# Two attention layers, two graph layers and a mixture-of-experts output

A Trainium2 kernel in raw Bass, and a series of changes to it. Each change is traced through the code, then its result is given.

The kernel runs two attention-plus-feed-forward layers on 1024 nodes of width 512, builds a 1024 by 1024 adjacency matrix from the edge list, runs two graph layers with it, and ends in a gated expert stage whose rows go to `out`. The five engines run separate programs: SP streams weights through `stage`, Pool splits them into high and low parts and adds bias rows, PE does the matmuls and transposes, ACT evacuates `psA`, and DVE evacuates `psV` and does the statistics and splits. `psA` and `psV` are rings of four banks, with `a_full`/`a_empty` and `v_full`/`v_empty` counting fills and releases, and the release counts start at `BANKS`. The adjacency stage uses `psV` banks 0 and 1 for accumulation and banks 2 and 3 for the turned result. All order between engines comes from semaphore counts, and the waits inside loops are computed from loop variables such as `L` and `g`.

## The inputs

The reference program's inputs, by name, type and shape:

~~~text
x: float32 [1024, 512]
src: int32 [17408]
dst: int32 [17408]
L0_gnn_W_rel1: float32 [512, 512]
L0_gnn_b_rel1: float32 [512]
L0_gnn_W_root1: float32 [512, 512]
L0_gnn_W_lin1: float32 [512, 512]
L0_gnn_b_lin1: float32 [512]
L0_gnn_W_rel2: float32 [512, 512]
L0_gnn_b_rel2: float32 [512]
L0_gnn_W_root2: float32 [512, 512]
L0_gnn_W_lin2: float32 [512, 512]
L0_gnn_b_lin2: float32 [512]
L0_mix_ln1_s: float32 [2, 512]
L0_mix_ln1_b: float32 [2, 512]
L0_mix_Wq: float32 [2, 512, 512]
L0_mix_bq: float32 [2, 512]
L0_mix_Wk: float32 [2, 512, 512]
L0_mix_bk: float32 [2, 512]
L0_mix_Wv: float32 [2, 512, 512]
L0_mix_bv: float32 [2, 512]
L0_mix_Wo: float32 [2, 512, 512]
L0_mix_bo: float32 [2, 512]
L0_mix_proj: float32 [2, 256, 64]
L0_mix_ln2_s: float32 [2, 512]
L0_mix_ln2_b: float32 [2, 512]
L0_mix_W1: float32 [2, 512, 2048]
L0_mix_b1: float32 [2, 2048]
L0_mix_W2: float32 [2, 2048, 512]
L0_mix_b2: float32 [2, 512]
L0_ffn_router_w: float32 [512, 8]
L0_ffn_w1: float32 [8, 512, 32]
L0_ffn_b1: float32 [8, 32]
L0_ffn_w2: float32 [8, 32, 512]
L0_ffn_b2: float32 [8, 512]
L0_ffn_gamma: float32 [8, 512]
L0_ffn_beta: float32 [8, 512]
~~~

## The kernel

This version passes the check below. Parts that the changes do not touch are left out, as marked.

~~~python
import concourse.bass as bass
from concourse import mybir
from contextlib import ExitStack
N, D, P = 1024, 512, 128
NT, KT = N // P, D // P
H = 2
NH, DH, M = 8, 64, 256
MT = M // P
E_TOT = 2 * 8192 + 1024
EC = E_TOT // P
EXP, EF = 8, 32
FC = 4
LAYERS = 2
EPS_LN, EPS_MOE, EPS_K = 1e-5, 1e-6, 1e-4
DN = float(DH) ** -0.25
SLOTS, PIECES = 4, 2
MIX_SLOTS = 4 + 2 * FC
GNN_SLOTS = 4
N_SLOTS = LAYERS * MIX_SLOTS + LAYERS * GNN_SLOTS
BANKS = 4
f32, f32r = mybir.dt.float32, mybir.dt.float32r
bf16, f16, i32, u32 = mybir.dt.bfloat16, mybir.dt.float16, mybir.dt.int32, mybir.dt.uint32
RMAX = bass.bass_isa.ReduceOp.max
ALU, ACT, AX = mybir.AluOpType, mybir.ActivationFunctionType, mybir.AxisListType
def numbered(names):
    return {name: i for i, name in enumerate(names)}
STEPS = NH // 2 * (NT // 2)
MIX_A = numbered(
# ... lines 29 to 49 left out
def ring_v_attention():
    for what, g in attention_order():
        if what == "ddk":
            yield from (("ddk", g, s, j) for s in range(NT // 2) for j in range(2))
        elif what != "ddq":
            yield from ((what, g, j) for j in range(2))
FFN_ORDER = [("f", 0), ("f", 1), ("g", 0), ("f", 2), ("g", 1), ("f", 3), ("g", 2), ("g", 3)]
MIX_V = numbered(
# ... lines 58 to 64 left out
NA, NV = len(MIX_A), len(MIX_V)
assert NA % BANKS == 0 and NV % BANKS == 0
MIX_SPLIT = numbered([n for n in MIX_A if n[0] in ("n1", "o", "n2", "f")])
NS = len(MIX_SPLIT)
MIX_W = numbered(["q", "k", "v", "o"] + [w for w in FFN_ORDER])
GNN_A = numbered([(w, h, m) for w in ("g", "l") for h in range(H) for m in range(KT)])
GNN_V = numbered([("p", t) for t in range(NT)])
def build(nc, x, ends_c, wstream, cols, rows, projt, gcols, b1col, small, w2, ident_c, headmask_c,
          repl_c, iota_c, iota8_c, out):
    ctx = ExitStack()
    with ctx:
        sem = lambda name: ctx.enter_context(nc.semaphore(name))
        sb = lambda name, shape, dt=f32: ctx.enter_context(nc.sbuf_tensor(name, shape, dt))
# ... lines 78 to 82 left out
        col_sb = sb("col_sb", [P, 40])
        gcol_sb = sb("gcol_sb", [P, LAYERS * 8])
        b1_sb = sb("b1_sb", [P, 2])
        ctx_sb = sb("ctx_sb", [P, 2, 2, MT, DH + 1])
# ... lines 87 to 100 left out
        KB = 1024
# ... lines 102 to 115 left out
        V = at("v_sb", [P, NT, NH // 2, 2 * (DH + 1)], f32, "v")
# ... lines 117 to 124 left out
        AT = at("adj_t", [P, NT, N], f32r, "q")
# ... lines 126 to 150 left out
        psA = ctx.enter_context(nc.psum_tensor("ps_a", [P, BANKS, 512], f32))
        psV = ctx.enter_context(nc.psum_tensor("ps_v", [P, BANKS, 512], f32))
        a_full, a_empty = sem("a_full"), sem("a_empty")
        v_full, v_empty = sem("v_full"), sem("v_empty")
        consts_in, x_in, par_in, ends_in = (sem(s) for s in
            ("consts_in", "x_in", "par_in", "ends_in"))
        w_in = [sem("w_in0"), sem("w_in1")]
        w_split = sem("w_split")
        staged, split = sem("staged"), sem("split")
        sq_ready = sem("sq_ready")
        normed = sem("normed")
        var_ready, eps_added, rstd_ready = sem("var_ready"), sem("eps_added"), sem("rstd_ready")
        kmax_ready, kall_ready, kbias_ready = sem("kmax_ready"), sem("kall_ready"), sem("kbias_ready")
        expk_done, expk_eps = sem("expk_done"), sem("expk_eps")
        qbias_ready = sem("qbias_ready")
        bias_added = sem("bias_added")
        v_chain = sem("v_chain")
        p_chain = sem("p_chain")
        hot_ready, hot_used = sem("hot_ready"), sem("hot_used")
        adj_full, adj_copied, adj_turned, adj_done = (sem(s) for s in
            ("adj_full", "adj_copied", "adj_turned", "adj_done"))
        gate_in, gate_exp = sem("gate_in"), sem("gate_exp")
        hots_ready, y_ready, stored = sem("hots_ready"), sem("y_ready"), sem("stored")
        rows_in, moe_in = sem("rows_in"), sem("moe_in")
        w_high, high, p_high = sem("w_high"), sem("high"), sem("p_high")
        held = sem("held")
        stats_done, x_normed, nkall_done = sem("stats_done"), sem("x_normed"), sem("nkall_done")
        qmax_done, rden_done, ends_done = sem("qmax_done"), sem("rden_done"), sem("ends_done")
        A_BASE, V_BASE, S_BASE = LAYERS * NA, LAYERS * NV, LAYERS * NS
        GA_T = A_BASE
        GA = GA_T + H * KT
        MA_T = GA + LAYERS * 16
        MA_H = MA_T + H * KT
        GV = V_BASE
        GV_X = GV + LAYERS * NT
        MV_L = GV_X + NT
        MV_O = MV_L + 1
        MV_R = MV_O + 6
        MV_Z = MV_R + 8
        MV_G = MV_Z + 2 * NT
        SP_T = S_BASE
        SP_G = SP_T + H * KT
        SP_M = SP_G + LAYERS * 16
        NORM_X, NORM_MIX = 0, 2 * NT
        NORM_G = LAYERS * NORM_MIX
        NORM_M = NORM_G + NT
        LN_MIX, LN_G, LN_M, LN_Y = 2, 2 + 4 * LAYERS, 4 + 4 * LAYERS, 6 + 4 * LAYERS
        W_GNN = LAYERS * MIX_SLOTS
        def free(i):
            return i + 1
        def done(i):
            return i + (1 + BANKS)
        def hold(engine):
            engine.sem_inc(held, 1)
        def nodes(t):
            return slice(t * P, (t + 1) * P)
        def half(h):
            return slice(h * 512, (h + 1) * 512)
        block = ctx.enter_context(nc.Block())
        @block.sync
        def _(sp):
            sp.dma_start(ident[:], ident_c).then_inc(consts_in, 16)
            sp.dma_start(headmask[:], headmask_c).then_inc(consts_in, 16)
            sp.dma_start(gcol_sb[:], gcols).then_inc(consts_in, 16)
            sp.dma_start(b1_sb[:], b1col).then_inc(consts_in, 16)
            sp.dma_start(iota8[:], iota8_c).then_inc(consts_in, 16)
            sp.dma_start(repl[:], repl_c).then_inc(consts_in, 16)
            for j in range(PIECES):
                sp.dma_start(stage[:, j, :], wstream[0, j]).then_inc(w_in[j], 16)
            with sp.Fori(1, N_SLOTS) as s:
                for j in range(PIECES):
                    sp.wait_ge(w_split, s * PIECES + (j - 1))
                    sp.dma_start(stage[:, j, :], wstream[s, j]).then_inc(w_in[j], 16)
            for t in range(NT):
                sp.wait_ge(v_empty, done(MV_G + 2 * NT + t))
                sp.dma_start(out[t * P:(t + 1) * P, :], Xm[:, t, :]).then_inc(stored, 16)
            sp.wait_ge(stored, 16 * NT)
        @block.tensor
        def _(pe):
            def mm3(ps, left, right, first, last):
                nc.tensor.matmul(ps, left[0], right[0], start=first, stop=False)
                nc.tensor.matmul(ps, left[0], right[1], start=False, stop=False)
                return nc.tensor.matmul(ps, left[1], right[0], start=False, stop=last)
            def part(tensors, k, columns):
                return tensors[0][:, k, columns], tensors[1][:, k, columns]
            def weight(slot, k, columns=slice(0, 512)):
                return Whi[:, slot, k, columns], Wlo[:, slot, k, columns]
            def bank_a(i, base=0):
                pe.wait_ge(a_empty, base + free(i))
                return psA[:, i % BANKS, :]
            def bank_v(i, base=0):
                pe.wait_ge(v_empty, base + free(i))
                return psV[:, i % BANKS, :]
            def turn(ps, sources, full):
                for n, source in enumerate(sources):
                    last = nc.tensor.transpose(ps[:, nodes(n)], source, ident[:])
                last.then_inc(full, 1)
            def into_t(w, right, m, h, ps):
                for k in range(KT):
                    last = mm3(ps, w(k, nodes(m)), part(right, k, half(h)), k == 0, k == KT - 1)
                return last
            def into_nat(w, left, t, ps):
                for k in range(KT):
                    last = mm3(ps, part(left, k, nodes(t)), w(k), k == 0, k == KT - 1)
                return last
            def slot_of(n):
                return lambda k, columns=slice(0, 512): weight(n, k, columns)
            pe.wait_ge(consts_in, 96)
            def mix_layer(L):
                a0, v0, s0 = L * NA, L * NV, L * NS
                def bank(ring, name):
                    return bank_a(MIX_A[name], a0) if ring == "a" else bank_v(MIX_V[name], v0)
                def written_a(name):
                    pe.wait_ge(a_empty, a0 + done(MIX_A[name]))
                def written_v(name):
                    pe.wait_ge(v_empty, v0 + done(MIX_V[name]))
                def weight_slot(name):
                    pe.wait_ge(w_split, L * (MIX_SLOTS * PIECES) + (MIX_W[name] + 1) * PIECES)
                    return slot_of(MIX_W[name] % SLOTS)
                def need_split(name):
                    pe.wait_ge(split, s0 + done(MIX_SPLIT[name]))
                def turn_normed(which):
                    for h in range(H):
                        pe.wait_ge(normed, L * NORM_MIX + (NT * (which - 1) + 4 * (h + 1)))
                        for k in range(KT):
                            turn(bank("a", (f"n{which}", h, k)), [nat[:, 4 * h + n, nodes(k)] for n in range(4)], a_full)
                turn_normed(1)
                def diag(w, m, h):
                    i = w * 8 + m * H + h
                    ps = bank("v", ("diag", w, m, h))
                    pe.wait_ge(sq_ready, L * 16 + (i + 1))
                    for n in range(4):
                        last = nc.tensor.matmul(ps[:, 2 * n:2 * n + 2], sq[:, i % 2, nodes(n)], headmask[:],
                                                start=True, stop=True)
                    last.then_inc(v_full, 1)
                behind = None
# ... lines 287 to 297 left out
                def scores(source, pair, s, banks, full):
                    for n in range(2):
                        for j in range(2):
                            head = slice(DH * j, DH * (j + 1))
                            last = nc.tensor.matmul(banks[j][:, M * n:M * (n + 1)],
                                                    source[head, pair, nodes(2 * s + n)], proj_sb[head, :],
                                                    start=True, stop=True)
                            if n == 1:
                                last.then_inc(full, 1)
                def ddk(pair):
                    for s in range(NT // 2):
                        scores(kT, pair, s, [bank("v", ("ddk", pair, s, j)) for j in range(2)], v_full)
# ... lines 310 to 354 left out
                for kind, c in FFN_ORDER:
# ... lines 356 to 361 left out
                    else:
                        need_split(("f", c, KT - 1, H - 1))
                        for t in range(NT):
                            into_nat(slot, fT[c % 2], t, bank("v", ("g", c, t))).then_inc(v_full, 1)
            with pe.Fori(0, LAYERS) as L:
                mix_layer(L)
            for h in range(H):
                pe.wait_ge(normed, NORM_G + 4 * (h + 1))
                for k in range(KT):
                    turn(bank_a(GA_T + h * KT + k), [xg[:, 4 * h + n, nodes(k)] for n in range(4)], a_full)
            pe.wait_ge(v_empty, done(V_BASE - 1))
            with pe.Fori(0, NT) as g:
                pe.wait_ge(hot_ready, g * EC + 1)
                pe.wait_ge(adj_copied, g)
                for s in range(2):
                    nc.tensor.matmul(psV[:, s, :], zeros[:], iota[:, half(s)], start=True, stop=False)
                with pe.Fori(0, EC // 2) as c:
                    for u in range(2):
                        pe.wait_ge(hot_ready, g * EC + c * 2 + (u + 1))
                        for s in range(2):
                            last = nc.tensor.matmul(psV[:, s, :], hot_dst[:, u, :], hot_src[:, u, half(s)],
                                                    start=False, stop=False)
                        last.then_inc(hot_used, 1)
                for s in range(2):
                    last = nc.tensor.matmul(psV[:, s, :], zeros[:], iota[:, half(s)], start=False, stop=True)
                last.then_inc(adj_full, 1)
                pe.wait_ge(adj_copied, g + 1)
                pe.wait_ge(adj_done, g * 2)
                for s in range(2):
                    turn(psV[:, 2 + s, :], [adj_nat[:, s, nodes(n)] for n in range(4)], adj_turned)
            pe.wait_ge(adj_done, 2 * NT)
            with pe.Fori(0, LAYERS) as L:
                w0 = L * (GNN_SLOTS * PIECES)
                pe.wait_ge(w_split, w0 + (W_GNN + 1) * PIECES)
                pe.wait_ge(split, L * 16 + done(SP_G - 1))
                for t in range(NT):
                    into_nat(slot_of(0), hT, t, bank_v(GV + t, L * NT)).then_inc(v_full, 1)
                pe.wait_ge(w_split, w0 + (W_GNN + 2) * PIECES)
                for h in range(H):
                    for m in range(KT):
                        ps = bank_a(GA + h * KT + m, L * 16)
                        for k in range(KT):
                            mm3(ps, weight(1, k, nodes(m)), part(hT, k, half(h)), k == 0, False)
                        pe.wait_ge(v_empty, L * NT + done(GV + NT - 1))
                        for t in range(NT):
                            for i in range(2):
                                last = nc.tensor.matmul(ps, Pr[i][:, t, nodes(m)], AT[:, t, half(h)],
                                                        start=False, stop=t == NT - 1 and i == 1)
                        last.then_inc(a_full, 1)
                pe.wait_ge(w_split, w0 + (W_GNN + 3) * PIECES)
                for h in range(H):
                    pe.wait_ge(split, L * 16 + done(SP_G + KT * (h + 1) - 1))
                    for m in range(KT):
                        into_t(slot_of(2), hT, m, h, bank_a(GA + 8 + h * KT + m, L * 16)).then_inc(a_full, 1)
            pe.wait_ge(y_ready, KT)
            for t in range(NT):
                turn(bank_v(GV_X + t), [hsum[:, k, nodes(t)] for k in range(KT)], v_full)
# ... lines 419 to 433 left out
            for m in range(2):
                for h in range(H):
# ... lines 436 to 438 left out
                    last.then_inc(a_full, 1)
            pe.wait_ge(hots_ready, 1)
            for q in range(3):
                for h in range(H):
# ... lines 443 to 448 left out
            for q in range(2):
                for m in range(2):
                    for h in range(H):
                        nc.tensor.matmul(bank_v(MV_R + 4 * q + 2 * m + h), repl[:, nodes(m)], hotT[q][:, half(h)],
                                         start=True, stop=True).then_inc(v_full, 1)
            for q in range(2):
                pe.wait_ge(v_empty, done(MV_R + 4 * q + 3))
                for t in range(NT):
                    ps = bank_v(MV_Z + q * NT + t)
                    for m in range(2):
                        nc.tensor.matmul(ps, hm[q][:, m, nodes(t)], w2_sb[:, m, :], start=m == 0, stop=False)
                    nc.tensor.matmul(ps, hotT[q][:, nodes(t)], small_sb[:, 0, :], start=False,
                                     stop=True).then_inc(v_full, 1)
            for q in range(3):
                for t in range(NT):
                    nc.tensor.matmul(bank_v(MV_G + q * NT + t), hotT[q][:, nodes(t)], small_sb[:, 1 + q // 2, :],
                                     start=True, stop=True).then_inc(v_full, 1)
        @block.scalar
        def _(act):
            act.sem_inc(a_empty, BANKS)
            for t in range(NT):
                act.dma_start(nat[:, t, :], x[t * P:(t + 1) * P, :]).then_inc(x_in, 16)
            def evacuate(i, n, base_a, base_s, func, own_wait=False, **how):
                act.wait_ge(a_full, base_a + (i + 1))
                act.wait_ge(split, base_s + free(n))
                if own_wait:
                    hold(act)
                nc.scalar.activation(work[:, n % 4, :], psA[:, i % BANKS, :], func, **how).then_inc(a_empty, 1)
            def mix_layer(L):
                a0, s0, v0 = L * NA, L * NS, L * NV
                act.wait_ge(a_empty, a0 + BANKS)
                act.wait_ge(bias_added, L * 2 * NT)
                act.wait_ge(v_empty, v0 + 1)
                act.dma_start(col_sb[:], cols[L]).then_inc(par_in, 16)
                act.dma_start(proj_sb[:], projt[L]).then_inc(par_in, 16)
                act.dma_start(rows_sb[:], rows[L].partition_broadcast(P)).then_inc(rows_in, 16)
                act.wait_ge(par_in, L * 32 + 32)
                def out(name, func, **how):
                    evacuate(MIX_A[name], MIX_SPLIT[name], a0, s0, func, **how)
                def column(n):
                    return col_sb[:, n:n + 1]
                for h in range(H):
                    for k in range(KT):
                        out(("n1", h, k), ACT.Identity, scale=column(k), bias=column(4 + k))
                for w, (name, dest) in enumerate((("q", qT), ("k", kT))):
                    for m in range(KT):
                        for h in range(H):
                            i, n = MIX_A[(name, m, h)], w * 8 + m * H + h
                            bias = column(8 + 4 * w + m)
                            act.wait_ge(a_full, a0 + (i + 1))
                            if n >= 2:
                                w2_, r = divmod(n - 2, 8)
                                act.wait_ge(v_full, v0 + (MIX_V[("diag", w2_, r // 2, r % 2)] + 1))
                            nc.scalar.activation(sq[:, n % 2, :], psA[:, i % BANKS, :], ACT.Square,
                                                 bias=bias).then_inc(sq_ready, 1)
                            nc.scalar.activation(dest[:, m, half(h)], psA[:, i % BANKS, :],
                                                 ACT.Identity, bias=bias).then_inc(a_empty, 1)
                def exp_k(pair, first, last):
                    act.wait_ge(kbias_ready, L * (NH // 2) + (pair + 1))
                    for n in range(first, last):
                        j, t = divmod(n, NT)
                        nc.scalar.activation(expk[:, j, t, :], expk[:, j, t, :], ACT.Exp, scale=DN,
                                             bias=kbias[:, pair, j, t:t + 1]).then_inc(expk_done, 1)
                exp_k(0, 0, 2 * NT)
                for g in range(STEPS):
                    pair, s = divmod(g, NT // 2)
                    for j in range(2):
                        i = MIX_A[("ddq", g, j)]
                        act.wait_ge(qbias_ready, L * 2 * STEPS + (2 * g + j + 1))
                        if g:
                            act.wait_ge(v_full, v0 + (MIX_V[("tr", g - 1, j)] + 1))
                        for n in range(2):
                            last = nc.scalar.activation(work[:, j, M * n:M * (n + 1)],
                                                        psA[:, i % BANKS, M * n:M * (n + 1)], ACT.Exp, scale=DN,
                                                        bias=qbias[:, g, j, n:n + 1])
                        last.then_inc(a_empty, 1)
                    if s and pair + 1 < NH // 2:
                        exp_k(pair + 1, (0, 6, 11)[s - 1], (6, 11, 16)[s - 1])
                for h in range(H):
                    for k in range(KT):
                        out(("o", h, k), ACT.Copy)
                for h in range(H):
                    for k in range(KT):
                        out(("n2", h, k), ACT.Identity, scale=column(16 + k), bias=column(20 + k))
                for c in range(FC):
                    for m in range(KT):
                        for h in range(H):
                            out(("f", c, m, h), ACT.Gelu_apprx_tanh, bias=column(24 + 4 * c + m))
            with act.Fori(0, LAYERS) as L:
                mix_layer(L)
            def gbias(L, n):
                return gcol_sb[:, bass.ds(L * 8 + n, 1)]
            act.wait_ge(v_empty, done(V_BASE - 1))
            act.wait_ge(bias_added, LAYERS * 2 * NT)
            for t in range(NT):
                act.dma_start(nat[:, t, :], x[t * P:(t + 1) * P, :]).then_inc(x_in, 16)
            act.dma_start(ends_i[:], ends_c).then_inc(ends_in, 16)
            act.dma_start(iota[:], iota_c.partition_broadcast(P)).then_inc(ends_in, 16)
            for n in range(H * KT):
                evacuate(GA_T + n, SP_T + n, 0, 0, ACT.Copy)
            with act.Fori(0, LAYERS) as L:
                for n in range(H * KT):
                    evacuate(GA + n, SP_G + n, L * 16, L * 16, ACT.Identity, True, bias=gbias(L, n % KT))
                for n in range(H * KT):
                    evacuate(GA + 8 + n, SP_G + 8 + n, L * 16, L * 16, ACT.Relu, True, bias=gbias(L, 4 + n % KT))
            act.wait_ge(v_full, MV_L)
            act.dma_start(small_sb[:], small).then_inc(moe_in, 16)
            act.dma_start(w2_sb[:], w2).then_inc(moe_in, 16)
            for n in range(H * KT):
                evacuate(MA_T + n, SP_M + n, 0, 0, ACT.Copy)
            for m in range(2):
                for h in range(H):
                    i = MA_H + 2 * m + h
                    act.wait_ge(a_full, i + 1)
                    nc.scalar.activation(h1[:, m, half(h)], psA[:, i % BANKS, :], ACT.Relu,
                                         bias=b1_sb[:, m:m + 1]).then_inc(a_empty, 1)
            act.wait_ge(gate_in, 1)
            nc.scalar.activation(gate[:, 1, :], gate[:, 0, :], ACT.Exp).then_inc(gate_exp, 1)
        @block.gpsimd
        def _(pool):
            nc.gpsimd.memset(nhalf[:], -0.5).then_inc(p_chain, 1)
            pool.wait_ge(p_chain, 1)
            def split_weight(s, slot):
                for j in range(PIECES):
                    whole = slice(2 * j, 2 * j + 2)
                    hi, lo = (w[:, slot, whole, :].rearrange("p a b -> p (a b)") for w in (Whi, Wlo))
                    pool.wait_ge(w_in[j], s * 16 + 16)
                    hold(pool)
                    nc.gpsimd.tensor_copy(hi, stage[:, j, :]).then_inc(w_high, 1)
                    pool.wait_ge(w_high, s * PIECES + (j + 1))
                    nc.gpsimd.tensor_tensor(lo, stage[:, j, :], hi.bitcast(f32), ALU.subtract).then_inc(w_split, 1)
            def inverse_deviation(base, n, columns, eps=EPS_LN):
                pool.wait_ge(var_ready, base + (n + 1))
                hold(pool)
                nc.gpsimd.tensor_scalar(vare[:, columns], mv[:, columns, 1], eps, None, ALU.add).then_inc(eps_added, 1)
                pool.wait_ge(eps_added, base + (n + 1))
                nc.gpsimd.tensor_tensor(rstd[:, columns], vare[:, columns], nhalf[:, columns], ALU.pow).then_inc(rstd_ready, 1)
            def both_halves(base, n, eps=EPS_LN):
                for h in range(H):
                    inverse_deviation(base, n + h, slice(4 * h, 4 * h + 4), eps)
            split_weight(0, 0)
            both_halves(0, 0)
            for n in range(1, 4):
                split_weight(n, n)
            def mix_layer(L):
                a0, v0 = L * NA, L * NV
                w_base = L * MIX_SLOTS
                def load(n, last_user):
                    ring, name = last_user
                    if ring == "a":
                        pool.wait_ge(a_full, a0 + (MIX_A[name] + 1))
                    else:
                        pool.wait_ge(v_full, v0 + (MIX_V[name] + 1))
                    split_weight(w_base + n, n % SLOTS)
                def add_row(r, ready):
                    pool.wait_ge(rows_in, L * 16 + 16)
                    pool.wait_ge(normed, L * NORM_MIX + ready)
                    for t in range(NT):
                        nc.gpsimd.tensor_tensor(Xm[:, t, :], Xm[:, t, :], rows_sb[:, r, :], ALU.add).then_inc(bias_added, 1)
                both_halves(L * 4, LN_MIX)
                add_row(1, NT)
                for pair in range(NH // 2):
                    pool.wait_ge(kmax_ready, L * (NH // 2) + (pair + 1))
                    hold(pool)
                    nc.gpsimd.partition_all_reduce(kall[:, pair, :], kmax1[:, pair, :], P, RMAX).then_inc(kall_ready, 1)
                    for j in range(2):
                        pool.wait_ge(expk_done, L * NH * NT + (2 * pair + j + 1) * NT)
                        hold(pool)
                        e = expk[:, j, :, :].rearrange("p t m -> p (t m)")
                        nc.gpsimd.tensor_scalar(e, e, EPS_K, None, ALU.add).then_inc(expk_eps, 1)
                    if pair < 3:
                        load(4 + pair, (("a", ("q", KT - 1, H - 1)), ("a", ("k", KT - 1, H - 1)), ("v", ("v", NT - 1)))[pair])
                both_halves(L * 4, LN_MIX + 2)
                add_row(2, 2 * NT)
                load(7, ("v", ("wo", NT - 1)))
                for n in range(8, 16):
                    kind, c = FFN_ORDER[n - 8]
                    load(n, ("a", ("f", c, KT - 1, H - 1)) if kind == "f" else ("v", ("g", c, NT - 1)))
            with pool.Fori(0, LAYERS) as L:
                mix_layer(L)
            both_halves(0, LN_G)
            for t in range(NT):
                pool.wait_ge(normed, NORM_G + NT)
                nc.gpsimd.tensor_tensor(Xm[:, t, :], Xm[:, t, :], nat[:, t, :], ALU.add).then_inc(bias_added, 1)
            pool.wait_ge(v_full, GV + NT)
            split_weight(W_GNN + 4, 0)
            pool.wait_ge(a_full, GA + 8)
            split_weight(W_GNN + 5, 1)
            pool.wait_ge(a_full, GA + 16)
            split_weight(W_GNN + 6, 2)
            split_weight(W_GNN + 7, 3)
# ... lines 640 to 643 left out
        def _(dve):
            dve.sem_inc(v_empty, BANKS)
            dve.sem_inc(split, BANKS)
            def statistics(source, columns):
                for t in columns:
                    last = nc.vector.bn_stats(stats[:, t % NT, :], source(t))
                last.then_inc(stats_done, 1)
            def aggregate(columns, count):
                dve.wait_ge(stats_done, count)
                hold(dve)
                for t in columns:
                    last = nc.vector.bn_aggr(mv[:, t, :], stats[:, t % NT, :])
                last.then_inc(var_ready, 1)
            def normalise(source, dest, sem_, base=0, n=0):
                for h in range(H):
                    tiles = range(4 * h, 4 * h + 4)
                    statistics(source, tiles)
                    aggregate(tiles, base + (n + h + 1))
                for h in range(H):
# ... lines 663 to 669 left out
            def split_block(n, base, hi, lo, after=None):
                dve.wait_ge(a_empty, after)
                nc.vector.tensor_copy(hi, work[:, n % 4, :]).then_inc(high, 1)
                dve.wait_ge(high, base + (n + 1))
                nc.vector.tensor_tensor(lo, work[:, n % 4, :], hi.bitcast(f32), ALU.subtract).then_inc(split, 1)
# ... lines 675 to 677 left out
            def mix_layer(L):
                a0, v0, s0 = L * NA, L * NV, L * NS
                def job(*name):
                    i = MIX_V[name]
                    dve.wait_ge(v_full, v0 + (i + 1))
                    return psV[:, i % BANKS, :]
                def split_t(name, tensors, k, h):
                    split_block(MIX_SPLIT[name], s0, tensors[0][:, k, half(h)], tensors[1][:, k, half(h)],
                                after=a0 + done(MIX_A[name]))
# ... lines 687 to 698 left out
                def ddk(pair):
                    for s in range(NT // 2):
                        for j in range(2):
                            ps = job("ddk", pair, s, j)
                            nc.vector.tensor_scalar(expk[:, j, 2 * s:2 * s + 2, :],
                                                    ps.rearrange("p (t m) -> p t m", m=M), 1.0, -3.0e38, ALU.mult, ALU.max,
                                                    accum_out=kmax[:, pair, j, s:s + 1]).then_inc(v_empty, 1)
                    dve.wait_ge(v_empty, v0 + done(MIX_V[("ddk", pair, NT // 2 - 1, 1)]))
                    nc.vector.tensor_reduce(kmax1[:, pair, :], kmax[:, pair, :, :], axis=AX.X,
                                            op=ALU.max).then_inc(kmax_ready, 1)
                def k_bias(pair):
                    dve.wait_ge(kall_ready, L * (NH // 2) + (pair + 1))
                    nc.vector.tensor_scalar(nkall[:, pair, :], kall[:, pair, :], -DN, None, ALU.mult).then_inc(nkall_done, 1)
                    dve.wait_ge(nkall_done, L * (NH // 2) + (pair + 1))
                    for j in range(2):
                        last = nc.vector.tensor_scalar(kbias[:, pair, j, :], ndiag[:, 1, :, 2 * pair + j],
                                                       nkall[:, pair, j:j + 1], None, ALU.add)
                    last.then_inc(kbias_ready, 1)
# ... lines 717 to 754 left out
                                                    ALU.mult).then_inc(v_empty, 1)
                    if what == "ddq" and s == 0 and pair + 1 < NH // 2:
                        k_bias(pair + 1)
                for h in range(H):
                    for k in range(KT):
                        split_t(("o", h, k), hT, k, h)
                def onto_residual(name, t):
                    ps = job(*name)
                    nc.vector.tensor_tensor(Xm[:, t, :], ps, Xm[:, t, :], ALU.add).then_inc(v_empty, 1)
                dve.wait_ge(bias_added, L * 2 * NT + NT)
                for t in range(NT):
                    onto_residual(("wo", t), t)
                dve.wait_ge(v_empty, v0 + done(MIX_V[("wo", NT - 1)]))
                normalise(lambda t: Xm[:, t, :], nat, normed, L * 4, LN_MIX + 2)
                for h in range(H):
                    for k in range(KT):
                        split_t(("n2", h, k), hT, k, h)
                dve.wait_ge(bias_added, L * 2 * NT + 2 * NT)
                for kind, c in FFN_ORDER:
                    if kind == "f":
                        for m in range(KT):
                            for h in range(H):
                                split_t(("f", c, m, h), fT[c % 2], m, h)
                    else:
                        if c:
                            dve.wait_ge(v_empty, v0 + done(MIX_V[("g", c - 1, NT - 1)]))
                        for t in range(NT):
                            onto_residual(("g", c, t), t)
            with dve.Fori(0, LAYERS) as L:
                mix_layer(L)
            dve.wait_ge(x_in, 2 * 16 * NT)
            dve.wait_ge(v_empty, done(V_BASE - 1))
            normalise(lambda t: nat[:, t, :], xg, normed, 0, LN_G)
            for n in range(H * KT):
                h, k = divmod(n, KT)
                split_block(SP_T + n, 0, hT[0][:, k, half(h)], hT[1][:, k, half(h)], after=done(GA_T + n))
            dve.wait_ge(ends_in, 32)
            nc.vector.tensor_copy(ends_f[:], ends_i[:]).then_inc(ends_done, 1)
            nc.vector.memset(zeros[:], 0.0).then_inc(ends_done, 1)
            dve.wait_ge(ends_done, 2)
            dve.sem_inc(hot_used, 2)
            with dve.Fori(0, NT) as g:
                with dve.Fori(0, EC // 2) as c:
                    for u in range(2):
                        dve.wait_ge(hot_used, g * EC + c * 2 + (u + 1))
                        edge = c * 2 + u
                        nc.vector.tensor_scalar(hot_dst[:, u, :], iota[:, bass.ts(g, P)], ends_f[:, 1, bass.ds(edge, 1)],
                                                None, ALU.is_equal)
                        nc.vector.tensor_scalar(hot_src[:, u, :], iota[:], ends_f[:, 0, bass.ds(edge, 1)],
                                                None, ALU.is_equal).then_inc(hot_ready, 1)
                dve.wait_ge(adj_full, g + 1)
                nc.vector.tensor_copy(adj_nat[:], psV[:, 0:2, :]).then_inc(adj_copied, 1)
                for s in range(2):
                    dve.wait_ge(adj_turned, g * 2 + (s + 1))
                    nc.vector.tensor_copy(AT[:, 4 * s:4 * s + 4, bass.ts(g, P)],
                                          psV[:, 2 + s, :].rearrange("p (a b) -> p a b", b=P)).then_inc(adj_done, 1)
            dve.wait_ge(bias_added, LAYERS * 2 * NT + NT)
            with dve.Fori(0, LAYERS) as L:
                for t in range(NT):
                    i = GV + t
                    dve.wait_ge(v_full, L * NT + (i + 1))
                    nc.vector.tensor_copy(Pr[0][:, t, :], psV[:, i % BANKS, :]).then_inc(p_high, 1)
                    dve.wait_ge(p_high, L * NT + (t + 1))
                    nc.vector.tensor_tensor(Pr[1][:, t, :], psV[:, i % BANKS, :], Pr[0][:, t, :].bitcast(f32),
                                            ALU.subtract).then_inc(v_empty, 1)
                for n in range(2 * H * KT):
                    stage_, h, m = n // 8, n // KT % H, n % KT
                    dve.wait_ge(a_full, L * 16 + (GA + 8 * stage_ + KT * h + KT))
                    split_block(SP_G + n, L * 16, hT[0][:, m, half(h)], hT[1][:, m, half(h)],
                                after=L * 16 + done(GA + n))
            dve.wait_ge(split, done(SP_M - 1))
            for k in range(KT):
                nc.vector.tensor_tensor(hsum[:, k, :], hT[0][:, k, :].bitcast(f32), hT[1][:, k, :].bitcast(f32),
                                        ALU.add).then_inc(y_ready, 1)
            for t in range(NT):
                i = GV_X + t
# ... lines 831 to 838 left out
            def then(instruction):
                steps[0] += 1
                instruction.then_inc(v_chain, 1)
                dve.wait_ge(v_chain, steps[0])
# ... lines 843 to 865 left out
            then(nc.vector.tensor_tensor(hot[:, 2, :, :], hot[:, 2, :, :], hotw[:], ALU.add))
            nc.vector.engine_nop().then_inc(hots_ready, 1)
            for q in range(3):
                for h in range(H):
# ... lines 870 to 904 left out
def kernel(**inputs):
# ... lines 906 to 912 left out
    def slot(w):
        return w.reshape(PIECES, 2, P, 512).transpose(0, 2, 1, 3).reshape(PIECES, P, 1024)
    def columns(v):
        return v.reshape(-1, P).T
    slots = []
    for l in range(LAYERS):
        slots += [slot(m(n)[l]) for n in ("Wq", "Wk", "Wv", "Wo")]
        for kind, c in FFN_ORDER:
# ... lines 921 to 929 left out
    data = {
# ... lines 931 to 933 left out
        "cols": np.stack([np.concatenate([columns(m(n)[l]) for n in ("ln1_s", "ln1_b", "bq", "bk", "ln2_s", "ln2_b", "b1")],
                                         axis=1) for l in range(LAYERS)]),
        "rows": np.stack([np.stack([m(n)[l] for n in ("bv", "bo", "b2")]) for l in range(LAYERS)]),
        "projt": np.stack([np.concatenate([m("proj")[l].T] * 2) for l in range(LAYERS)]),
# ... lines 938 to 945 left out
        "iota8_c": np.tile(np.arange(EXP, dtype=np.float32), (P, 1)),
# ... lines 947 to 949 left out
    aps = {n: nc.dram_tensor(n, v.shape, mybir.dt.from_np(v.dtype), kind="ExternalInput").ap() for n, v in data.items()}
    out = nc.dram_tensor("out", (N, D), f32, kind="ExternalOutput").ap()
# ... lines 952 to 955 left out
~~~

## The check

Each version is built for the chip and then run in the instruction-level simulator with its race detector on. The run must end, and the outputs must be finite and agree with the reference within bounds. A version can fail by a data race (a PSUM bank conflict among them), a semaphore race, a deadlock, NaN or inf, wrong values, a read of memory that it has not written, or a refusal by the build. The simulator fills memory that was never written with NaN and refuses most reads of bytes that still belong to an earlier tile.

## Change 1, to the kernel above

~~~diff
--- before.py
+++ after.py
@@ -372,7 +372,7 @@
             pe.wait_ge(v_empty, done(V_BASE - 1))
             with pe.Fori(0, NT) as g:
                 pe.wait_ge(hot_ready, g * EC + 1)
-                pe.wait_ge(adj_copied, g)
+                pe.wait_ge(adj_copied, g + 1)
                 for s in range(2):
                     nc.tensor.matmul(psV[:, s, :], zeros[:], iota[:, half(s)], start=True, stop=False)
                 with pe.Fori(0, EC // 2) as c:
@@ -385,11 +385,11 @@
                 for s in range(2):
                     last = nc.tensor.matmul(psV[:, s, :], zeros[:], iota[:, half(s)], start=False, stop=True)
                 last.then_inc(adj_full, 1)
-                pe.wait_ge(adj_copied, g + 1)
-                pe.wait_ge(adj_done, g * 2)
+                pe.wait_ge(adj_copied, g + 2)
+                pe.wait_ge(adj_done, g * 2 + 2)
                 for s in range(2):
                     turn(psV[:, 2 + s, :], [adj_nat[:, s, nodes(n)] for n in range(4)], adj_turned)
-            pe.wait_ge(adj_done, 2 * NT)
+            pe.wait_ge(adj_done, 2 * NT + 2)
             with pe.Fori(0, LAYERS) as L:
                 w0 = L * (GNN_SLOTS * PIECES)
                 pe.wait_ge(w_split, w0 + (W_GNN + 1) * PIECES)
@@ -477,7 +477,7 @@
             def mix_layer(L):
                 a0, s0, v0 = L * NA, L * NS, L * NV
                 act.wait_ge(a_empty, a0 + BANKS)
-                act.wait_ge(bias_added, L * 2 * NT)
+                act.wait_ge(bias_added, L * 2 * NT + 1)
                 act.wait_ge(v_empty, v0 + 1)
                 act.dma_start(col_sb[:], cols[L]).then_inc(par_in, 16)
                 act.dma_start(proj_sb[:], projt[L]).then_inc(par_in, 16)
@@ -539,7 +539,7 @@
             def gbias(L, n):
                 return gcol_sb[:, bass.ds(L * 8 + n, 1)]
             act.wait_ge(v_empty, done(V_BASE - 1))
-            act.wait_ge(bias_added, LAYERS * 2 * NT)
+            act.wait_ge(bias_added, LAYERS * 2 * NT + 1)
             for t in range(NT):
                 act.dma_start(nat[:, t, :], x[t * P:(t + 1) * P, :]).then_inc(x_in, 16)
             act.dma_start(ends_i[:], ends_c).then_inc(ends_in, 16)
@@ -566,6 +566,7 @@
             nc.scalar.activation(gate[:, 1, :], gate[:, 0, :], ACT.Exp).then_inc(gate_exp, 1)
         @block.gpsimd
         def _(pool):
+            pool.sem_inc(bias_added, 1)
             nc.gpsimd.memset(nhalf[:], -0.5).then_inc(p_chain, 1)
             pool.wait_ge(p_chain, 1)
             def split_weight(s, slot):
@@ -761,7 +762,7 @@
                 def onto_residual(name, t):
                     ps = job(*name)
                     nc.vector.tensor_tensor(Xm[:, t, :], ps, Xm[:, t, :], ALU.add).then_inc(v_empty, 1)
-                dve.wait_ge(bias_added, L * 2 * NT + NT)
+                dve.wait_ge(bias_added, L * 2 * NT + (NT + 1))
                 for t in range(NT):
                     onto_residual(("wo", t), t)
                 dve.wait_ge(v_empty, v0 + done(MIX_V[("wo", NT - 1)]))
@@ -769,7 +770,7 @@
                 for h in range(H):
                     for k in range(KT):
                         split_t(("n2", h, k), hT, k, h)
-                dve.wait_ge(bias_added, L * 2 * NT + 2 * NT)
+                dve.wait_ge(bias_added, L * 2 * NT + (2 * NT + 1))
                 for kind, c in FFN_ORDER:
                     if kind == "f":
                         for m in range(KT):
@@ -793,6 +794,8 @@
             nc.vector.memset(zeros[:], 0.0).then_inc(ends_done, 1)
             dve.wait_ge(ends_done, 2)
             dve.sem_inc(hot_used, 2)
+            dve.sem_inc(adj_copied, 1)
+            dve.sem_inc(adj_done, 2)
             with dve.Fori(0, NT) as g:
                 with dve.Fori(0, EC // 2) as c:
                     for u in range(2):
@@ -808,7 +811,7 @@
                     dve.wait_ge(adj_turned, g * 2 + (s + 1))
                     nc.vector.tensor_copy(AT[:, 4 * s:4 * s + 4, bass.ts(g, P)],
                                           psV[:, 2 + s, :].rearrange("p (a b) -> p a b", b=P)).then_inc(adj_done, 1)
-            dve.wait_ge(bias_added, LAYERS * 2 * NT + NT)
+            dve.wait_ge(bias_added, LAYERS * 2 * NT + NT + 1)
             with dve.Fori(0, LAYERS) as L:
                 for t in range(NT):
                     i = GV + t
~~~

The change gives `bias_added` and `adj_copied` a starting credit of one and `adj_done` a credit of two, and raises the waits on them by those amounts. Two things are to be checked: whether every wait on the three semaphores still stands for the same number of finished adds or copies, and whether each credit is posted before any engine must have it to go on.

Pool's adds raise `bias_added` by 16 a layer and by 8 afterwards. Its five printed waits, two on ACT and three on DVE, each rise by one. Less the credit they stand for 16L, 32, 16L + 8, 16L + 16 and 40 finished adds, the same numbers as without credit. On `adj_copied`, `g + 1` and `g + 2` less one are g and g + 1 copies. On `adj_done`, `g * 2 + 2` and `2 * NT + 2` less two are 2g and 16 copies into `AT`. All meanings are kept.

Pool's `pool.sem_inc(bias_added, 1)` is the first line of its program and stands behind no wait, so ACT's need of 1 at L = 0 is met. DVE posts its two credits before its adjacency loop. PE's first act in group 0 is to wait on `hot_ready`, which DVE raises only inside that loop, after the credits. DVE gets there on ACT's `x_in` reload, Pool's `both_halves(0, LN_G)`, `a_empty` counts fed by PE's `GA_T` turns, which precede PE's loop, and `ends_in` DMAs. No engine waits for a credit that sits behind it.

Verdict: it passes the check.

Result: the version passed the check.

## Change 2, on top of change 1

~~~diff
--- before.py
+++ after.py
@@ -539,7 +539,7 @@
             def gbias(L, n):
                 return gcol_sb[:, bass.ds(L * 8 + n, 1)]
             act.wait_ge(v_empty, done(V_BASE - 1))
-            act.wait_ge(bias_added, LAYERS * 2 * NT + 1)
+            act.wait_ge(bias_added, LAYERS * 2 * NT)
             for t in range(NT):
                 act.dma_start(nat[:, t, :], x[t * P:(t + 1) * P, :]).then_inc(x_in, 16)
             act.dma_start(ends_i[:], ends_c).then_inc(ends_in, 16)
@@ -762,7 +762,7 @@
                 def onto_residual(name, t):
                     ps = job(*name)
                     nc.vector.tensor_tensor(Xm[:, t, :], ps, Xm[:, t, :], ALU.add).then_inc(v_empty, 1)
-                dve.wait_ge(bias_added, L * 2 * NT + (NT + 1))
+                dve.wait_ge(bias_added, L * 2 * NT + NT)
                 for t in range(NT):
                     onto_residual(("wo", t), t)
                 dve.wait_ge(v_empty, v0 + done(MIX_V[("wo", NT - 1)]))
~~~

The change lowers by one two waits on `bias_added`, ACT's before it reloads `nat` and DVE's before the `wo` calls of `onto_residual`, while the starting credit stays. Two things are to be checked: whether ACT's reload of `nat` comes after every earlier read of that buffer, and whether all `NT` adds of `add_row(1, NT)` into `Xm` are finished before `onto_residual` touches the same tiles.

ACT's wait for 32 is met by the credit and 31 adds. Those adds read `Xm` and `rows_sb`, not `nat`. PE's `turn_normed` reads `nat`, and ACT has already waited on `a_full` for every bank those turns fill. The line above, `act.wait_ge(v_empty, done(V_BASE - 1))`, asks for all releases of both layers. The last are DVE's `g` tiles, behind the unchanged wait `L * 2 * NT + (2 * NT + 1)`, which at L = 1 means all 32 adds. The reload therefore follows every earlier use.

DVE's wait for 16L + 8 now stands for 7 adds of the layer. Pool issues `add_row(1, NT)` before `partition_all_reduce`. The Trainium skill's GPSIMD page says that each core finishes its share of one instruction before the next and that completion joins all eight cores, so a `kall_ready` count implies all eight adds. `k_bias` waits on it, ACT's `exp_k(0, 0, 2 * NT)` waits on `kbias_ready` before evacuating `o`, and DVE's `o` splits wait on those releases before the `wo` calls. The eighth add is finished too.

Verdict: it passes the check.

Result: the version passed the check.

## Change 3, on top of change 1

~~~diff
--- before.py
+++ after.py
@@ -372,7 +372,7 @@
             pe.wait_ge(v_empty, done(V_BASE - 1))
             with pe.Fori(0, NT) as g:
                 pe.wait_ge(hot_ready, g * EC + 1)
-                pe.wait_ge(adj_copied, g + 1)
+                pe.wait_ge(adj_copied, g)
                 for s in range(2):
                     nc.tensor.matmul(psV[:, s, :], zeros[:], iota[:, half(s)], start=True, stop=False)
                 with pe.Fori(0, EC // 2) as c:
~~~

The change lowers the tensor engine's wait on `adj_copied` at the top of each adjacency group from `g + 1` to `g`, with the starting credit of one kept. Two things are to be checked: whether the previous group's copy out of `psV[:, 0:2, :]` is finished before the opening matmuls overwrite those banks, and whether `adj_nat` holds the current group's rows when `turn` reads it.

With the credit of one, a wait for g at the top of group g stands for g - 1 copies, one short of the previous group's. But PE's program had `pe.wait_ge(adj_copied, g + 2)` before that group's turns. In group g - 1 this is g + 1, the credit plus g copies. The Trainium skill's TensorE page says that matmuls start in program order, so the opening matmuls come after that wait and the copy out of `psV[:, 0:2, :]` is finished. In group 0 there is no earlier copy, and `pe.wait_ge(v_empty, done(V_BASE - 1))` before the loop has asked for every release of the mix layers.

The wait before `turn` is untouched: `g + 2` is the credit plus g + 1 copies, so `adj_nat` holds group g. DVE cannot replace it early, because its waits on `adj_turned` for `g * 2 + 1` and `g * 2 + 2` stand before the next group's `tensor_copy` into `adj_nat`. A lower count also cannot hold PE any longer than before.

Verdict: it passes the check.

Result: the version passed the check.

## Change 4, on top of change 1

~~~diff
--- before.py
+++ after.py
@@ -477,7 +477,7 @@
             def mix_layer(L):
                 a0, s0, v0 = L * NA, L * NS, L * NV
                 act.wait_ge(a_empty, a0 + BANKS)
-                act.wait_ge(bias_added, L * 2 * NT + 1)
+                act.wait_ge(bias_added, L * 2 * NT)
                 act.wait_ge(v_empty, v0 + 1)
                 act.dma_start(col_sb[:], cols[L]).then_inc(par_in, 16)
                 act.dma_start(proj_sb[:], projt[L]).then_inc(par_in, 16)
~~~

The change lowers ACT's wait on `bias_added` at the start of `mix_layer` from `L * 2 * NT + 1` to `L * 2 * NT`, with the starting credit kept. Two things are to be checked: whether the previous layer's `add_row` reads of `rows_sb` are all finished before the DMA overwrites it, and whether the reloads of `col_sb` and `proj_sb` come after their last readers.

At L = 1 the wait is 16, met by the credit and 15 adds, while layer 0 makes 16 adds that read `rows_sb`. In the next line of the same gate, `act.wait_ge(v_empty, v0 + 1)` asks for NV + 1. Four of that are the starting `BANKS`, so NV - 3 releases are done. DVE's last 32 releases of a layer are the `g` calls of `onto_residual`, all behind `dve.wait_ge(bias_added, L * 2 * NT + (2 * NT + 1))`. That is 17 in layer 0, the credit plus all 16 adds. Only three releases can be missing, so the adds have finished before the DMA. At L = 0 there is no earlier layer to protect.

`col_sb` feeds ACT's own activations, and `act.wait_ge(a_empty, a0 + BANKS)` asks for all NA releases of the previous layer, the `f` evacuations included. `proj_sb` is read by PE's `scores`. PE's `mix_layer` ends with the `FFN_ORDER` loop, matmuls complete in program order, and ACT's `f` evacuations waited on `a_full`. Both reloads follow their readers.

Verdict: it passes the check.

Result: the version passed the check.

## Change 5, to the kernel above

~~~diff
--- before.py
+++ after.py
@@ -566,6 +566,7 @@
             nc.scalar.activation(gate[:, 1, :], gate[:, 0, :], ACT.Exp).then_inc(gate_exp, 1)
         @block.gpsimd
         def _(pool):
+            pool.sem_inc(bias_added, 1)
             nc.gpsimd.memset(nhalf[:], -0.5).then_inc(p_chain, 1)
             pool.wait_ge(p_chain, 1)
             def split_weight(s, slot):
~~~

The change makes Pool add one to `bias_added` at the start of its program and leaves every wait on that semaphore as it was. Two things are to be checked: whether ACT's reload of `rows_sb` comes after the previous layer's last `add_row` read, and whether all `NT` adds of `add_row(1, NT)` into `Xm` are finished when DVE starts the `wo` calls of `onto_residual`.

At L = 1 ACT's wait for 16 is met by the credit and 15 adds. `act.wait_ge(v_empty, v0 + 1)` also asks for `("g", 3, t)` releases. Their weights pass `weight_slot`, whose `w_split` count Pool reaches only after `add_row(2, 2 * NT)` on its queue, so the reload of `rows_sb` is ordered.

The `wo` wait stands for seven adds. The eighth precedes `partition_all_reduce` on Pool, and `kall_ready`, `kbias_ready` and the `o` releases carry that order to DVE before the `wo` calls.

The third reader is not so covered. `dve.wait_ge(bias_added, L * 2 * NT + 2 * NT)` is 16 in layer 0, met by the credit and 15 adds. The sixteenth is the add of `add_row(2, 2 * NT)` at t = `NT - 1`, which writes that tile of `Xm`. `onto_residual(("g", 0, t), t)` reads the same tile behind that wait, the waits of the `f` splits on `a_empty` and its own on `v_full`. The products behind these use weights 4 to 6, split in the `pair` loop before `add_row(2, 2 * NT)`. No count puts DVE's read after Pool's write, so the two race.

Verdict: it fails with a data race.

Result: the version failed with a data race.

~~~text
RaceCondition: Single-core race (core 0)
READ(xm_52) without proper synchronization with prior op WRITE(xm_52) which is Pool instruction #82, but this READ is only synchronized with Pool instructions through #81.
Prior Instruction I-5511 :  PL TensorTensor out=[dt.float32@xm_52_set+3584:[[4096, 128], [1, 512]]] in=[dt.float32@xm_52_set+3584:[[4096, 128], [1, 512]], dt.float32@rows_sb_62_set+1024:[[1536, 128], [1, 512]]] op=AluOpType.add  update:S[bias_added]++1
Current Instruction I-7242 : DVE TensorTensor wait:S[v_full]>=R[DVE_tmp_7239] out=[dt.float32@xm_52_set+3584:[[4096, 128], [1, 512]]] in=[dt.float32@ps_v_set+1536:[[2048, 128], [1, 512]], dt.float32@xm_52_set+3584:[[4096, 128], [1, 512]]] op=AluOpType.add  update:S[v_empty]++1
~~~

## Change 6, to the kernel above

~~~diff
--- before.py
+++ after.py
@@ -761,7 +761,7 @@
                 def onto_residual(name, t):
                     ps = job(*name)
                     nc.vector.tensor_tensor(Xm[:, t, :], ps, Xm[:, t, :], ALU.add).then_inc(v_empty, 1)
-                dve.wait_ge(bias_added, L * 2 * NT + NT)
+                dve.wait_ge(bias_added, L * 2 * NT + (NT + 1))
                 for t in range(NT):
                     onto_residual(("wo", t), t)
                 dve.wait_ge(v_empty, v0 + done(MIX_V[("wo", NT - 1)]))
~~~

The change raises by one the count of `bias_added` that DVE waits for before the `wo` calls of `onto_residual`. Two things are to be checked: whether all `NT` adds of `add_row(1, NT)` into `Xm` are finished before `onto_residual` touches those tiles, and whether Pool can bring `bias_added` to `L * 2 * NT + (NT + 1)` without work that DVE does only after this wait.

`bias_added` starts at zero and rises only with finished adds of Pool. At L = 0 the raised wait asks for 9, and the first eight are those of `add_row(1, NT)`. All tiles of `Xm` have their row before `onto_residual`, so the first place holds.

The ninth add is the first of `add_row(2, 2 * NT)`. In front of it on Pool stands `both_halves(L * 4, LN_MIX + 2)`. With `LN_MIX` = 2, its first `inverse_deviation` waits for `var_ready` at 0 + 4 + 1 = 5. DVE raises `var_ready` in `aggregate`, and the fifth count belongs to `normalise(lambda t: Xm[:, t, :], nat, normed, L * 4, LN_MIX + 2)`, which DVE's program places after the `wo` calls.

So DVE stands at `bias_added` 8 of 9 and waits for Pool, while Pool stands at `var_ready` 4 of 5 and waits for DVE. With no `wo` bank released, PE stops on `v_empty` once the ring of four is full, and ACT gets no `n2` bank on `a_full`. Nothing can move, so the run does not end.

Verdict: it deadlocks.

Result: the version deadlocked.

~~~text
DeadlockException: Deadlock detected!
simulate(): machine quiescent with 29 timeline(s) still parked — deadlock:
  core 0 I-1924: parked on DeviceAcquire { device: Engine { engine: PE, component: WAIT_STAGE }, role: OTHER, parts: DeviceParts { mask: 65535, mode: 0 } }
  core 0 I-1924: parked on SemWait { wait: SyncWait { sync_type: semaphore, id: 103, ant_name: Some("v_empty"), wait_mode: sem_ge_reg, wait_value: None, wait_reg: Some("PE_tmp_1921") }, receive_overhead_ns: 29 }
  core 0 I-1925: parked on DeviceAcquire { device: Engine { engine: PE, component: WAIT_STAGE }, role: OTHER, parts: DeviceParts { mask: 65535, mode: 0 } }
  core 0 I-1926: parked on DeviceAcquire { device: Engine { engine: PE, component: WAIT_STAGE }, role: OTHER, parts: DeviceParts { mask: 65535, mode: 0 } }
[cut]
~~~
